# A change to a kernel

A Trainium2 kernel in raw Bass for eight cores. Each change is traced through the code before it is run; then its result is given, and at the end why.

## The inputs

The reference program's inputs, by name, type and shape, before any split over the cores:

~~~text
x: float32 [4, 512, 512]
ctx_1024: float32 [4, 512, 256]
fside_BxSx2_0: float32 [4, 512, 2]
L0_xattn_Wq: float32 [512, 512]
L0_xattn_Wkv: float32 [256, 1024]
L0_xattn_Wout: float32 [512, 512]
L0_xattn_bout: float32 [512]
L0_ffn_w1: float32 [2048, 512]
L0_ffn_w2: float32 [512, 2048]
L0_ffn_gamma: float32 [512]
~~~

## The kernel

This version passes the check below. Parts that the changes do not touch are left out, as marked.

~~~python
from contextlib import ExitStack
import math
import numpy as np
import concourse.bass as bass
from concourse import mybir
F32 = mybir.dt.float32
BF16 = mybir.dt.bfloat16
ALU = mybir.AluOpType
ACT = mybir.ActivationFunctionType
AX = mybir.AxisListType
CORES = 8
P = 128
B, N, DIM = 4, 512, 512
CTX = 256
HEADS, HD = 32, 16
HIDDEN = 2048
SHARES = CORES // B
KEYS = N
QUERIES = N // SHARES
SPAN = KEYS + QUERIES
KT, QT = KEYS // P, QUERIES // P
TILES = KT + QT
CH, CCH, HCH = DIM // P, CTX // P, HIDDEN // P
HPC = P // HD
GH = 4
GROUPS = HEADS // GH
SLOTS = GROUPS
PARTS, TERMS = 3, 6
Q_PART, K_PART = (0, 0, 0, 1, 1, 2), (0, 1, 2, 0, 1, 0)
ROWS = TERMS * HD
MROWS = 2 * GH
TWO_ONES = float(np.array([0x3F803F80], np.uint32).view(np.float32)[0])
A_TILES = GH * QT
PAIRED = 2
OCH = (GROUPS - PAIRED) // 2
COMPACT = 2
COMPACT_COLS = 2 * GH * QUERIES // P
W_LOADS = tuple(range(0, 8193, 1024)), (0, 2048, 5120, 8192)
SUM_PIECE = 1024
SUM_PIECES = CH * HIDDEN // SUM_PIECE
SUM1_SLOTS = {2: 3, 4: 4, 7: 5, 9: 6, 11: 7}
SUM2_SLOTS = {14: 0, 18: 1, 22: 5, 25: 6}
VECTOR_SUMS = (2, 3, 4, 7)
TOTAL_GROUP = 3
POOL_SECOND = 2
SIGNED = SUM_PIECES - POOL_SECOND
START_FILLERS = 11
QUARTERS = 4
QUARTER = HIDDEN // QUARTERS
QUANTIZED = ({"vector": (0,), "gpsimd": (1, 2, 3)}, {"vector": (0, 1), "gpsimd": (2, 3)})
SCALE = 1.0 / math.sqrt(HD)
FREQS = [float(np.float32(10000.0) ** np.float32(-i / 4)) for i in range(4)]
ROUND = 12582912.0
TWO_PI_HI = 6.28125
TWO_PI_LO = 2 * math.pi - TWO_PI_HI
PI_F32 = 3.1415925
LN_EPS = 1e-5
RMS_EPS = 1e-6
class Room:
    def __init__(self, free):
        self.free, self.at = free, 0
    def take(self, *shape):
        size = math.prod(shape)
        piece = self.free[:, self.at:self.at + size]
        self.at += size
        if len(shape) == 1:
            return piece
        names = "abcd"[:len(shape)]
        return piece.rearrange(f"p ({' '.join(names)}) -> p {' '.join(names)}", **dict(zip(names, shape)))
def build(nc, A):
    out_dram = nc.dram_tensor("out_dram", (OCH, 2 * GH, 2, HD, QUERIES), F32, kind="Internal").ap()
    inverse_dram = nc.dram_tensor("inverse_dram", (COMPACT, 2 * GH, QUERIES), F32, kind="Internal").ap()
    with ExitStack() as ctx:
        sb = lambda name, shape, dt=F32: ctx.enter_context(nc.sbuf_tensor(name, shape, dt))
        ps = lambda name, banks=1: ctx.enter_context(nc.psum_tensor(name, [P, banks * 512], F32))
        sem = nc.alloc_semaphore
        ident = sb("ident", [P, P])
        ident_bf = sb("ident_bf", [P, P], BF16)
        ones = sb("ones", [P, P])
        minus_half = sb("minus_half", [P, 1])
        minus_round = sb("minus_round", [P, 1])
        x_in = sb("x_in", [P, QT, DIM])
        w_raw = sb("w_raw", [P, 2, CH * HIDDEN])
        tern = sb("tern", [P, 2, CH * HIDDEN], BF16)
        shift = sb("shift", [P, PAIRED, P])
        row_picks = sb("row_picks", [P, GH, PAIRED])
        own_rows = sb("own_rows", [P, PAIRED])
        table_warmer = sb("table_warmer", [P, 2])
        wout = sb("wout", [P, OCH, DIM])
        wout_last = sb("wout_last", [P, DIM])
        o_last = sb("o_last", [P, QUERIES])
        inv_last = sb("inv_last", [P, QUERIES])
        q_t = sb("q_t", [P, SLOTS, GH, QUERIES], BF16)
        k_t = sb("k_t", [P, SLOTS, GH, KEYS], BF16)
        v = sb("v", [P, KT, HEADS, 2 * HD])
        weights = sb("weights", [P, KT, GH * QUERIES])
        selector = sb("selector", [P, GH])
        neg_max = sb("neg_max", [P, GROUPS, A_TILES, 2])
        neg_rest = sb("neg_rest", [P, A_TILES])
        neg_parts = sb("neg_parts", [P, GROUPS, QT, GH, 2], BF16)
        o_sb = sb("o_sb", [P, 3, QUERIES])
        filler = o_sb[:, 2, :].bitcast(BF16)
        o_t = sb("o_t", [P, OCH, QUERIES])
        sums_t = sb("sums_t", [P, OCH, QUERIES])
        compact = sb("compact", [P, COMPACT, COMPACT_COLS])
        stats = sb("stats", [P, QT, 6])
        mean_var = sb("mean_var", [P, QT, 2])
        var_eps = sb("var_eps", [P, QT])
        rstd = sb("rstd", [P, QT])
        bias = sb("bias", [P, DIM])
        gamma = sb("gamma", [P, DIM])
        h_largest = sb("h_largest", [P, QT, QUARTERS])
        w_sums1 = sb("w_sums1", [P, SUM_PIECES])
# ... lines 114 to 133 left out
        trig_t = table_room.take(2, SPAN)
        roped = Room(w_raw[:, 1, W_LOADS[1][1]:])
        parts = roped.take(2 * PARTS * SPAN // 2).bitcast(BF16).rearrange("p (u r t) -> p u r t", u=2, r=PARTS)
        rot = roped.take(3, SPAN)
        rot_b = roped.take(2, SPAN)
        rot_of = [rot[:, (0, 1, 0, 2)[c], :] for c in range(CH)]
        late = Room(w_raw[:, :, :].rearrange("p m c -> p (m c)"))
        stats3 = late.take(QT, 6)
        mean_var3 = late.take(QT, 2)
        power_in = late.take(QT)
        norm = late.take(QT)
        biggest = late.take(QT)
        limit = late.take(QT)
        floor = late.take(QT)
        to_int = late.take(QT)
        from_int = late.take(QT)
        h_biggest = late.take(QT)
        h_limit = late.take(QT)
        h_inv = late.take(QT)
        h_from_int = late.take(QT)
        x1 = late.take(QT, DIM)
        centered = late.take(QT, DIM)
        hidden = late.take(QT, HIDDEN)
        q_int = late.take(QT * DIM // 2).bitcast(BF16).rearrange("p (n c) -> p n c", n=QT)
        q_int_t = late.take(QT * DIM // 2).bitcast(BF16).rearrange("p (n c t) -> p n c t", n=QT, c=CH)
        h_int = late.take(QT * HIDDEN // 2).bitcast(BF16).rearrange("p (n c) -> p n c", n=QT)
        h_int_t = late.take(QT * HIDDEN // 2).bitcast(BF16).rearrange("p (n c t) -> p n c t", n=QT, c=HCH)
        y = late.take(QT, DIM)
        ps_a = [ps("ps_a0"), ps("ps_a1")]
        ps_b = [ps("ps_b0", 2), ps("ps_b1", 2)]
        ps_t = ps("ps_t")
        ps_o = ps("ps_o")
        pos_landed, ctx_landed, x_landed = sem("pos_landed"), sem("ctx_landed"), sem("x_landed")
        wk_landed, wq_landed = [[sem(f"{name}_landed{c}") for c in range(CH - 1)] for name in ("wk", "wq")]
        wv_landed, wout_landed, const_landed, gamma_landed = sem("wv_landed"), sem("wout_landed"), sem("const_landed"), sem("gamma_landed")
        w_landed = [[sem(f"w_landed{m}_{c}") for c in range(len(W_LOADS[m]) - 1)] for m in range(2)]
        pool_step, consts_made, chain = sem("pool_step"), sem("consts_made"), sem("chain")
        angles_done, sines, trig_spread, trig_turned, tables = sem("angles_done"), sem("sines"), sem("trig_spread"), sem("trig_turned"), sem("tables")
        var_done, rstd_done, xn_done, xn_turned, xt_done = sem("var_done"), sem("rstd_done"), sem("xn_done"), sem("xn_turned"), sem("xt_done")
        k_done, q_done, v_done, v_copied = sem("k_done"), sem("q_done"), sem("v_done"), sem("v_copied")
        k_roped, q_roped, added = sem("k_roped"), sem("q_roped"), sem("added")
        first_added, first_high, first_rest, first_mid, first_low = [[sem(f"{name}_{of}") for of in ("keys", "queries")]
                                                                     for name in ("first_added", "first_high", "first_rest", "first_mid", "first_low")]
# ... lines 177 to 187 left out
        b_done, exp_done, pv_done, o_copied = sem("b_done"), sem("exp_done"), sem("pv_done"), sem("o_copied")
        o_stored = [sem(f"o_stored{g}") for g in range(GROUPS)]
        o_landed = [sem(f"o_landed{c}") for c in range(OCH)]
        sums_landed, inverse_stored = [[sem(f"{name}{c}") for c in range(COMPACT)] for name in ("sums_landed", "inverse_stored")]
        compact_inverted = sem("compact_inverted")
        inverted, scaled, shift_made, sums_moved = sem("inverted"), sem("scaled"), sem("shift_made"), sem("sums_moved")
        inverted_last, scaled_last = sem("inverted_last"), sem("scaled_last")
        paired_masked, outputs_joined = sem("paired_masked"), sem("outputs_joined")
        rows_picked, rows_known = sem("rows_picked"), sem("rows_known")
        bias_added, wo_done, x1_copied, power_ready, powered = sem("bias_added"), sem("wo_done"), sem("x1_copied"), sem("power_ready"), sem("powered")
        centered_done, q_rounded, q_made, q_turned, q_copied = sem("centered_done"), sem("q_rounded"), sem("q_made"), sem("q_turned"), sem("q_copied")
        q_scaled, from_int_made, least_set = sem("q_scaled"), sem("from_int_made"), sem("least_set")
        h_done, gelu_done, h_scaled = sem("h_done"), sem("gelu_done"), sem("h_scaled")
        h_rounded = {engine: sem(f"h_rounded_{engine}") for engine in ("vector", "gpsimd")}
        h_made = [[sem(f"h_made{n}_{part}") for part in range(QUARTERS)] for n in range(QT)]
        h_turned, h_copied = sem("h_turned"), sem("h_copied")
        y_summed, y_done, y_stored = sem("y_summed"), sem("y_done"), sem("y_stored")
        term_rows = lambda term: slice(term, ROWS, TERMS)
        CHUNK_MOVED = 16 * 2 * TERMS
        v_bank = lambda kt: ps_t if kt == 0 else ps_o
        h_bank = lambda n, part: (ps_o, ps_t)[part % 2][:, 0:QUARTER // 2] if n == 0 else ps_b[part // 2][:, part % 2 * QUARTER:part % 2 * QUARTER + QUARTER // 2]
        quarters_by = lambda engine, n, part: sum(len(QUANTIZED[m][engine]) for m in range(n)) + QUANTIZED[n][engine].index(part) + 1
        xt_bank = lambda n: (ps_t[:, :], ps_b[1][:, KEYS:KEYS + DIM])[n]
        with nc.Block() as block:
            @block.sync
            def _(sp):
                def move_keys(c, part):
                    for term in range(TERMS):
                        if K_PART[term] == part:
                            sp.dma_start(k_t[term_rows(term), 2 * c:2 * c + 2, :, :].rearrange("d g h t -> d (g h) t"),
                                         parts[:, c % 2, part, 0:KEYS]).then_inc(qk_landed[c], 16)
                def move_queries(c, part):
                    for term in range(TERMS):
                        if Q_PART[term] == part:
                            sp.dma_start(q_t[term_rows(term), 2 * c:2 * c + 2, :, :].rearrange("d g h t -> d (g h) t"),
                                         parts[:, c % 2, part, KEYS:SPAN]).then_inc(qk_landed[c], 16)
                def load_projections(first, end):
                    for to, name, landed in ((wk, "wk", wk_landed), (wq, "wq", wq_landed)):
                        sp.dma_start(to[:, first:end, :, :], A[name][first:end].rearrange("c p i m -> p c i m")).then_inc(landed[first], 16)
                def copy_selectors(half):
                    first, end = ((1, GROUPS // 2), (GROUPS // 2, GROUPS))[half]
                    sp.wait_ge(first_selector, 1)
                    sp.dma_start(k_t[ROWS:ROWS + MROWS, first:end, :, :].rearrange("p s h k -> p s (h k)"),
                                 k_t[ROWS:ROWS + MROWS, 0, :, :].rearrange("p h k -> p (h k)").unsqueeze(1).broadcast_to([MROWS, end - first, GH * KEYS])
                                 ).then_inc(selectors[half], 16)
                def move_first(k, part):
                    sp.wait_ge((first_high, first_mid, first_low)[part][k], 1)
                    (move_keys, move_queries)[k](0, part)
                def move_part(c, part):
                    if part == 0:
                        sp.wait_ge(high_done, c)
                    elif part == 1:
                        sp.wait_ge(mid_done, c)
                    else:
                        sp.wait_ge(low_done[c], 1)
                    move_keys(c, part)
                    move_queries(c, part)
                def load_w(m, c):
                    first, end = W_LOADS[m][c], W_LOADS[m][c + 1]
                    at = P * (m * CH * HIDDEN + first)
                    sp.dma_start(w_raw[:, m, first:end], A["w"][at:at + P * (end - first)].rearrange("(p k) -> p k", p=P)).then_inc(w_landed[m][c], 16)
                def store_out(g):
                    sp.wait_ge(o_copied, g + 1)
                    sp.dma_start(out_dram[g // 2, GH * (g % 2):GH * (g % 2) + GH].rearrange("h e d t -> (h e d) t"), o_sb[:, g % 3, :]).then_inc(o_stored[g], 16)
                def load_sums(c):
                    for g in (2 * c, 2 * c + 1):
                        sp.wait_ge(o_stored[g], 16)
                    sp.dma_start(compact[:, c, :], out_dram[c, :, 1, 0, :].rearrange("h (a b) -> h a b", b=COMPACT_COLS)).then_inc(sums_landed[c], 16)
                    sp.dma_start(o_t[:, c, :], out_dram[c, :, 0, :, :]).then_inc(o_landed[c], 16)
                def store_inverse(c):
                    sp.wait_ge(compact_inverted, c + 1)
                    sp.dma_start(inverse_dram[c].rearrange("h (a b) -> (h a) b", b=COMPACT_COLS), compact[:, c, :]).then_inc(inverse_stored[c], 16)
                def spread_inverse(c):
                    sp.wait_ge(inverse_stored[c], 16)
                    sp.dma_start(sums_t[:, c, :], inverse_dram[c].unsqueeze(1).broadcast_to([2 * GH, HD, QUERIES])).then_inc(o_landed[c], 16)
                def load_out(c):
                    for g in (2 * c, 2 * c + 1):
                        sp.wait_ge(o_stored[g], 16)
                    for e, to in ((0, o_t), (1, sums_t)):
                        sp.dma_start(to[:, c, :], out_dram[c, :, e, :, :]).then_inc(o_landed[c], 16)
# ... lines 268 to 300 left out
                store_out(1)
                sp.dma_start(gamma[:, :], A["gamma"].partition_broadcast(P)).then_inc(gamma_landed, 16)
                store_out(2)
                load_sums(0)
# ... lines 305 to 320 left out
            def _(pe):
                def fill(bank):
                    pe.matmul(bank, filler[:, 0:P], filler[:, :], start=True, stop=True)
                def project_k(c):
                    if c == 0:
                        pe.wait_ge(ctx_landed, 16)
                    if c < CH - 1:
                        pe.wait_ge(wk_landed[c], 16)
                    if c >= 2:
                        pe.wait_ge(k_roped, c - 1)
                    for cc in range(CCH):
                        mm = pe.matmul(ps_b[c % 2][:, 0:KEYS], wk[:, c, cc, :], ctx_t[:, cc, :], start=(cc == 0), stop=(cc == CCH - 1))
                    mm.then_inc(k_done, 1)
                def project_q(c, rows=range(CH)):
                    if c == 0:
                        pe.wait_ge(xt_done, QT)
                    if c < CH - 1:
                        pe.wait_ge(wq_landed[c], 16)
                    if c >= 2:
                        pe.wait_ge(q_roped, c - 1)
                    for cc in rows:
                        mm = pe.matmul(ps_b[c % 2][:, KEYS:SPAN], wq[:, c, cc, :], x_t[:, cc, :], start=(cc == 0), stop=(cc == CH - 1))
                    if cc == CH - 1:
                        mm.then_inc(q_done, 1)
# ... lines 345 to 356 left out
                def turn_tables():
                    pe.wait_ge(consts_made, 1)
                    pe.wait_ge(trig_spread, 4)
                    for k in range(2):
                        for t in range(TILES):
                            to = ps_a[k][:, bass.ts(t, P)] if t < KT else ps_o[:, bass.ts(QT * k + t - KT, P)]
                            tr = pe.transpose(to, spread_trig[:, k, t, :], ident[:, :])
                    tr.then_inc(trig_turned, 1)
                def turn_x(n):
                    pe.wait_ge(xn_done, n + 1)
                    for c in range(CH):
                        tr = pe.transpose(xt_bank(n)[:, bass.ts(c, P)], xn[:, n, bass.ts(c, P)], ident[:, :])
                    tr.then_inc(xn_turned, 1)
                def logits_a(g, n):
                    if n == 0:
                        pe.wait_ge(qk_landed[g // 2], CHUNK_MOVED)
                    k = A_TILES * g + n
                    if k == 0:
                        pe.wait_ge(tables, 2)
                    if k >= 2:
                        pe.wait_ge(a_taken, k - 1)
                    h, t = n // QT, n % QT
                    pe.matmul(ps_a[k % 2][:, :], q_t[0:ROWS, g % SLOTS, h, bass.ts(t, P)], k_t[0:ROWS, g % SLOTS, h, :],
                              start=True, stop=True).then_inc(a_done, 1)
# ... lines 381 to 412 left out
                def values(g, kt):
                    if g == 0 and kt == 0:
                        pe.wait_ge(v_ones, 1)
                        pe.wait_ge(v_copied, KT)
                    if kt == 0 and g > 0:
                        pe.wait_ge(o_copied, g)
                    pe.wait_ge(exp_done, KT * g + kt + 1)
                    columns = v[:, kt, :, :].rearrange("p h d -> p (h d)")
                    for h in range(GH):
                        at = 2 * HD * (GH * g + h) - (HD if g == GROUPS - 1 else 0)
                        mm = pe.matmul(ps_o[bass.ts(h, 32), 0:QUERIES], columns[:, at:at + 2 * HD], weights[:, kt, bass.ts(h, QUERIES)],
                                       start=(kt == 0), stop=(kt == KT - 1), skip_group_check=True)
                    mm.then_inc(pv_done, 1)
                def move_sums(g):
                    which = g - (GROUPS - PAIRED)
                    if which == 0:
                        pe.wait_ge(shift_made, 1 + PAIRED)
                        pe.wait_ge(w_scaled, 2)
                    pe.wait_ge(o_copied, g + 1)
                    pe.matmul(ps_t[:, 0:QUERIES], shift[:, which, :], o_sb[:, g % 3, :], start=(which == 0), stop=(which == PAIRED - 1)).then_inc(sums_moved, 1)
                def sum_weights(m):
                    pe.wait_ge(w_total_in, m + 1)
                    pe.wait_ge(neg_copied, (TOTAL_GROUP + 1, GROUPS)[m])
                    pe.matmul(ps_t[:, 256 + m:257 + m], ones[:, :], w_sum[:, m:m + 1], start=True, stop=True, skip_group_check=True).then_inc(w_total, 1)
                def add_residual(n):
                    if n == 0:
                        pe.wait_ge(a_taken, A_TILES * GROUPS)
                    pe.wait_ge(bias_added, n + 1)
                    pe.matmul(ps_a[n][:, :], ident[:, :], x_in[:, n, :], start=True, stop=False)
                def project_out(n, c):
                    if n == 0 and c == 0:
                        pe.wait_ge(wout_landed, 32)
                    pe.wait_ge(scaled, c + 1)
                    pe.matmul(ps_a[n][:, :], o_t[:, c, bass.ts(n, P)], wout[:, c, :], start=False, stop=False)
                def project_last(n):
                    pe.wait_ge(scaled_last, n + 1)
                    pe.matmul(ps_a[n][:, :], o_last[:, bass.ts(n, P)], wout_last[:, :], start=False, stop=True).then_inc(wo_done, 1)
                def turn_q(n):
                    pe.wait_ge(q_made, n + 1)
                    rows = (ps_t, ps_o)[n][:, 0:DIM // 2].bitcast(BF16)
                    if n == 0:
                        pe.wait_ge(scaled_last, QT)
                    for c in range(CH):
                        tr = pe.transpose(rows[:, bass.ts(c, P)], q_int[:, n, bass.ts(c, P)], ident_bf[:, :])
                    tr.then_inc(q_turned, 1)
                def first_layer(n, part):
                    if n == 0 and part == 0:
                        pe.wait_ge(cut_made, SUM_PIECES)
                        pe.wait_ge(exp_done, KT * GROUPS)
                    pe.wait_ge(q_copied, n + 1)
                    if n > 0:
                        pe.wait_ge(gelu_done, QUARTERS * (n - 1) + part + 1)
# ... lines 465 to 469 left out
                def turn_h(n, part):
# ... lines 471 to 473 left out
                    elif part < 2:
                        pe.wait_ge(q_copied, QT)
                    else:
                        pe.wait_ge(h_copied, part - 1)
# ... lines 478 to 542 left out
                for g in range(1, GROUPS):
                    for kt in range(KT):
                        ahead, quarter = divmod(KT * g + 6 + kt, KT)
                        if ahead < GROUPS:
                            logits_a(ahead, 2 * quarter)
                        if (g, kt) != (1, 0):
                            logits_b(g, kt)
                        if ahead < GROUPS:
                            logits_a(ahead, 2 * quarter + 1)
                        if kt == 2 and g + 1 < GROUPS:
                            turn_max(g + 1)
                        if kt == 1 and g == TOTAL_GROUP:
                            sum_weights(0)
                        if kt == 1 and g == GROUPS - 1:
                            sum_weights(1)
                        if kt < 2 and g > 1:
                            values(g - 1, kt + 2)
                        if kt >= 2:
                            values(g, kt - 2)
                        if g == GROUPS - 2 and kt == 2:
                            add_residual(0)
                values(GROUPS - 1, KT - 2)
                move_sums(GROUPS - 2)
                values(GROUPS - 1, KT - 1)
                move_sums(GROUPS - 1)
                project_out(0, 0)
                project_out(0, 1)
                project_out(0, 2)
                project_last(0)
                add_residual(1)
                for c in range(OCH):
                    project_out(1, c)
                project_last(1)
                turn_q(0)
                for part in range(QUARTERS):
                    if part == QUARTERS - 1:
                        turn_q(1)
                    first_layer(0, part)
                for part in range(QUARTERS):
                    if part == QUARTERS - 1:
                        turn_h(0, 0)
                    first_layer(1, part)
                turn_h(0, 1)
                parts_of = [(n, part) for n in range(QT) for part in range(QUARTERS)]
                for at, (n, part) in enumerate(parts_of):
                    second_layer(n, part, range(1))
                    if 1 < at + 1 < len(parts_of):
# ... lines 590 to 592 left out
            def _(act):
                def sum_piece(c):
                    if c * SUM_PIECE in W_LOADS[0]:
                        act.wait_ge(w_landed[0][W_LOADS[0].index(c * SUM_PIECE)], 16)
                    if c > 0:
                        act.wait_ge(w_summed1, c)
                    act.activation(junk[:, 0:SUM_PIECE], w_raw[:, 0, bass.ts(c, SUM_PIECE)], ACT.Abs, accum_out=w_sums1[:, c:c + 1]).then_inc(w_summed1, 1)
                def sum_second(c):
                    act.wait_ge(w_landed[1][sum(c * SUM_PIECE >= end for end in W_LOADS[1][1:])], 16)
                    at = list(SUM2_SLOTS.values()).index(c)
                    if at == 0:
                        act.wait_ge(w_summed1, SUM_PIECES)
                    else:
                        act.wait_ge(w_summed2, at)
                    act.activation(junk[:, 0:SUM_PIECE], w_raw[:, 1, bass.ts(c, SUM_PIECE)], ACT.Abs, accum_out=w_sums2[:, c:c + 1]).then_inc(w_summed2, 1)
                def sign_piece(c):
                    act.wait_ge(w_rounded, SUM_PIECES + c - POOL_SECOND + 1)
                    cols = bass.ts(c, SUM_PIECE)
                    act.activation(tern[:, 1, cols], w_raw[:, 1, cols], ACT.Sign, bias=minus_round[:, 0:1]).then_inc(signs_made, 1)
                def copy_xt(n):
                    act.wait_ge(xn_turned, n + 1)
                    act.activation(x_t[:, :, bass.ts(n, P)], xt_bank(n).rearrange("p (c t) -> p c t", t=P), ACT.Copy).then_inc(xt_done, 1)
                def copy_v(kt):
                    act.wait_ge(v_done, kt + 1)
                    act.activation(v[:, kt, :, 0:HD], v_bank(kt)[:, :].rearrange("p (h d) -> p h d", d=HD), ACT.Copy).then_inc(v_copied, 1)
                def first_parts(k, cols, part):
                    act.wait_ge((first_added, first_rest)[part][k], 1)
                    act.activation(parts[:, 0, part, cols], rot[:, 0, cols], ACT.Copy).then_inc((first_high, first_mid)[part][k], 1)
                def high_second():
                    act.wait_ge(added, 1)
                    act.activation(parts[:, 1, 0, :], rot_of[1], ACT.Copy).then_inc(high_done, 1)
                def middle_second():
                    act.wait_ge(rest_done[1], 1)
                    act.activation(parts[:, 1, 1, :], rot_of[1], ACT.Copy).then_inc(mid_done, 1)
                def copy_max(g):
                    act.wait_ge(neg_turned, g + 1)
                    rows = ps_t[ROWS:ROWS + MROWS, 0:QUERIES // 2].bitcast(BF16)
                    act.activation(q_t[ROWS:ROWS + MROWS, g, :, :], rows.unsqueeze(1).broadcast_to([MROWS, GH, QUERIES]), ACT.Copy).then_inc(neg_copied, 1)
                def copy_out(g):
                    act.wait_ge(pv_done, KT * (g + 1))
                    if g >= 3:
                        act.wait_ge(o_stored[g - 3], 16)
                    act.activation(o_sb[:, g % 3, :], ps_o[:, 0:QUERIES], ACT.Copy).then_inc(o_copied, 1)
                def exponent(g, kt):
                    act.wait_ge(b_done, KT * g + kt + 1)
                    if g == 0 and kt == 2:
                        act.wait_ge(q_roped, CH)
                    if g > 0:
                        act.wait_ge(pv_done, KT * (g - 1) + kt + 1)
                    act.activation(weights[:, kt, :], ps_b[kt % 2][:, :], ACT.Exp, scale=SCALE).then_inc(exp_done, 1)
                def copy_q(n):
                    act.wait_ge(q_turned, n + 1)
                    act.activation(q_int_t[:, n, :, :].rearrange("p c t -> p (c t)"), (ps_t, ps_o)[n][:, 0:DIM // 2].bitcast(BF16), ACT.Copy).then_inc(q_copied, 1)
                def gelu(n, part):
                    act.wait_ge(h_done, QUARTERS * n + part + 1)
                    act.wait_ge(from_int_made, n + 1)
                    act.activation(hidden[:, n, bass.ts(part, QUARTER)], ps_b[part // 2][:, bass.ts(part % 2, QUARTER)], ACT.Gelu, scale=from_int[:, n:n + 1]).then_inc(gelu_done, 1)
                def copy_x1(n):
                    act.wait_ge(centered_done, n + 1)
                    act.activation(x1[:, n, :], ps_a[n][:, :], ACT.Copy).then_inc(x1_copied, 1)
                def copy_h(n, part):
                    act.wait_ge(h_turned, QUARTERS * n + part + 1)
                    act.activation(h_int_t[:, n, bass.ts(part, QUARTER // P), :].rearrange("p c t -> p (c t)"), h_bank(n, part).bitcast(BF16), ACT.Copy).then_inc(h_copied, 1)
# ... lines 656 to 662 left out
                for k in range(2):
                    act.activation(trig_t[:, k, 0:KEYS], ps_a[k][:, :], ACT.Copy).then_inc(tables, 1)
                act.activation(trig_t[:, :, KEYS:SPAN], ps_o[:, :].rearrange("p (k t) -> p k t", k=2), ACT.Copy).then_inc(tables, 1)
                for n in range(QT):
                    copy_xt(n)
# ... lines 668 to 718 left out
            def _(dve):
                count = [0]
                def chained(ins):
                    count[0] += 1
                    ins.then_inc(chain, 1)
                    dve.wait_ge(chain, count[0])
                flat = lambda t: t.rearrange("p a t f -> p (a t f)")
                def angles():
# ... lines 727 to 737 left out
                    chained(dve.scalar_tensor_tensor(flat(angle), flat(turns), -TWO_PI_LO, flat(angle), ALU.mult, ALU.add))
                    dve.tensor_scalar(flat(angle), flat(angle), PI_F32, -PI_F32, ALU.min, ALU.max).then_inc(angles_done, 1)
                def spread_tables():
                    dve.wait_ge(sines, 1)
                    rows = spread_trig.rearrange("p k t (e f h) -> p k t e f h", e=2, h=HPC)
                    for k in range(2):
                        for e in range(2):
                            dve.tensor_scalar(rows[:, k, :, e, :, :], trig[:, k, :, :].unsqueeze(3).broadcast_to([P, TILES, 8, HPC]),
                                              -1.0 if (k, e) == (0, 0) else 1.0, None, ALU.mult).then_inc(trig_spread, 1)
                def layernorm_stats(n):
                    dve.wait_ge(x_landed, 16)
                    chained(dve.bn_stats(stats[:, n, :], x_in[:, n, :]))
                    chained(dve.bn_aggr(mean_var[:, n, :], stats[:, n, :]))
                    dve.tensor_scalar(var_eps[:, n:n + 1], mean_var[:, n, 1:2], LN_EPS, None, ALU.add).then_inc(var_done, 1)
                def layernorm(n):
                    dve.wait_ge(rstd_done, n + 1)
                    dve.tensor_scalar(xn[:, n, :], x_in[:, n, :], mean_var[:, n, 0:1], rstd[:, n:n + 1], ALU.subtract, ALU.mult).then_inc(xn_done, 1)
                def rotate(c, at, width, source_done, done):
                    u, cols = c % 2, slice(at, at + width)
                    dve.wait_ge(source_done, c + 1)
                    dve.tensor_tensor(rot_of[c][:, cols], ps_b[u][:, cols], trig_t[:, 1, cols], ALU.mult)
                    for e in range(2):
                        to, other = slice(64 * e, 64 * e + 64), slice(64 - 64 * e, 128 - 64 * e)
                        ins = dve.tensor_tensor(rot_b[to, u, cols], ps_b[u][other, cols], trig_t[to, 0, cols], ALU.mult)
                    ins.then_inc(done, 1)
                def rotate_k(c):
                    if c == 2:
                        for of in range(2):
                            dve.wait_ge(first_low[of], 1)
                    if c == 3:
                        dve.wait_ge(added, 1)
                    rotate(c, 0, KEYS, k_done, k_roped)
                def rotate_q(c):
                    rotate(c, KEYS, QUERIES, q_done, q_roped)
                def first_sum(k, cols):
                    dve.wait_ge((k_roped, q_roped)[k], 1)
                    dve.tensor_tensor(rot[:, 0, cols], rot[:, 0, cols], rot_b[:, 0, cols], ALU.add).then_inc(first_added[k], 1)
                def first_remainder():
                    dve.wait_ge(first_high[0], 1)
                    dve.tensor_tensor(rot[:, 0, 0:KEYS], rot[:, 0, 0:KEYS], parts[:, 0, 0, 0:KEYS], ALU.subtract).then_inc(first_rest[0], 1)
                def first_lowest():
                    dve.wait_ge(first_mid[0], 1)
                    dve.tensor_tensor(parts[:, 0, 2, 0:KEYS], rot[:, 0, 0:KEYS], parts[:, 0, 1, 0:KEYS], ALU.subtract).then_inc(first_low[0], 1)
                def take_max(g, n):
                    k = A_TILES * g + n
                    dve.wait_ge(a_done, k + 1)
                    dve.tensor_reduce(neg_max[:, g, n, 0:1], ps_a[k % 2][:, :], AX.X, ALU.max, negate=True).then_inc(a_taken, 1)
                def maxima(g, e):
                    return neg_max[:, g, :, e].rearrange("p (h t) -> p h t", h=GH)
                def max_part(g, e):
                    return neg_parts[:, g, :, :, e].rearrange("p t h -> p h t")
                def split_high(g):
                    dve.wait_ge(a_taken, A_TILES * (g + 1))
                    dve.tensor_reduce(max_part(g, 0), maxima(g, 0).unsqueeze(3), AX.X, ALU.max).then_inc(neg_high, 1)
                def split_low(g):
                    dve.wait_ge(neg_high, 3 * g + 1)
                    dve.tensor_reduce(maxima(g, 1), max_part(g, 0).unsqueeze(3), AX.X, ALU.max, negate=True).then_inc(neg_high, 1)
                    dve.wait_ge(neg_high, 3 * g + 2)
                    dve.tensor_reduce(neg_rest[:, :], neg_max[:, g, :, :], AX.X, ALU.add).then_inc(neg_high, 1)
                    dve.wait_ge(neg_high, 3 * g + 3)
                    dve.tensor_reduce(max_part(g, 1), neg_rest.rearrange("p (h t e) -> p h t e", h=GH, e=1), AX.X, ALU.max).then_inc(neg_ready, 1)
                def sum_second(c):
                    dve.wait_ge(w_landed[1][sum(c * SUM_PIECE >= end for end in W_LOADS[1][1:])], 16)
                    dve.tensor_reduce(w_sums2[:, c:c + 1], w_raw[:, 1, bass.ts(c, SUM_PIECE)], AX.X, ALU.add, apply_absolute_value=True).then_inc(vector_summed, 1)
                def add_sums(m):
                    if m == 0:
                        dve.wait_ge(w_summed1, SUM_PIECES)
                    else:
                        dve.wait_ge(w_summed2, len(SUM2_SLOTS))
                        dve.wait_ge(vector_summed, len(VECTOR_SUMS))
                    dve.tensor_reduce(w_sum[:, m:m + 1], (w_sums1, w_sums2)[m][:, :], AX.X, ALU.add).then_inc(w_total_in, 1)
                def scale_weights(m):
                    dve.wait_ge(w_total, m + 1)
                    chained(dve.tensor_scalar(w_mean[:, m:m + 1], ps_t[:, 256 + m:257 + m], 1.0 / (DIM * HIDDEN), 1e-5, ALU.mult, ALU.max))
                    dve.reciprocal(w_scale[:, m:m + 1], w_mean[:, m:m + 1]).then_inc(w_scaled, 1)
                def invert(c, t):
                    dve.wait_ge(o_landed[c], 32)
                    dve.reciprocal(sums_t[:, c, bass.ts(t, P)], sums_t[:, c, bass.ts(t, P)]).then_inc(inverted, 1)
                def invert_compact(c):
                    dve.wait_ge(sums_landed[c], 16)
                    dve.reciprocal(compact[:, c, :], compact[:, c, :]).then_inc(compact_inverted, 1)
                def scale(c):
                    if c < COMPACT:
                        dve.wait_ge(o_landed[c], 32)
                    else:
                        dve.wait_ge(inverted, QT)
                    dve.tensor_tensor(o_t[:, c, :], o_t[:, c, :], sums_t[:, c, :], ALU.mult).then_inc(scaled, 1)
                def pick_rows():
                    dve.wait_ge(rows_picked, 3)
                    dve.tensor_reduce(own_rows[:, :], row_picks.rearrange("p h e -> p e h"), AX.X, ALU.max).then_inc(rows_known, 1)
                def mask_paired():
                    dve.wait_ge(o_copied, GROUPS - 1)
                    dve.wait_ge(rows_known, 1)
                    dve.tensor_scalar(o_last[:, :], o_sb[:, (GROUPS - 2) % 3, :], own_rows[:, 0:1], None, ALU.mult).then_inc(paired_masked, 1)
                def join_outputs(n):
                    tokens = bass.ts(n, P)
                    if n == 0:
                        dve.wait_ge(o_copied, GROUPS)
                        dve.wait_ge(paired_masked, 1)
                    dve.scalar_tensor_tensor(o_last[:, tokens], o_sb[:, (GROUPS - 1) % 3, tokens], own_rows[:, 1:2], o_last[:, tokens], ALU.mult, ALU.add).then_inc(outputs_joined, 1)
                def invert_last(n):
                    tokens = bass.ts(n, P)
                    dve.wait_ge(sums_moved, PAIRED)
                    dve.reciprocal(inv_last[:, tokens], ps_t[:, tokens]).then_inc(inverted_last, 1)
                def scale_last(n):
                    tokens = bass.ts(n, P)
                    dve.wait_ge(inverted_last, n + 1)
                    dve.wait_ge(outputs_joined, n + 1)
                    dve.tensor_tensor(o_last[:, tokens], o_last[:, tokens], inv_last[:, tokens], ALU.mult).then_inc(scaled_last, 1)
                def normalize(n):
                    dve.wait_ge(wo_done, n + 1)
                    chained(dve.bn_stats(stats3[:, n, :], ps_a[n][:, :]))
                    dve.bn_aggr(mean_var3[:, n, :], stats3[:, n, :]).then_inc(power_ready, 1)
                    dve.wait_ge(power_ready, n + 1)
                    dve.wait_ge(gamma_landed, 16)
                    dve.scalar_tensor_tensor(centered[:, n, :], ps_a[n][:, :], mean_var3[:, n, 0:1], gamma[:, :], ALU.subtract, ALU.mult).then_inc(centered_done, 1)
                    dve.wait_ge(centered_done, n + 1)
                    chained(dve.tensor_reduce(biggest[:, n:n + 1], centered[:, n, :], AX.X, ALU.max, apply_absolute_value=True))
                    dve.wait_ge(powered, 3 * n + 3)
                    chained(dve.tensor_scalar(limit[:, n:n + 1], biggest[:, n:n + 1], floor[:, n:n + 1], 1 / 127.0, ALU.max, ALU.mult))
                    dve.reciprocal(to_int[:, n:n + 1], limit[:, n:n + 1]).then_inc(q_scaled, 1)
                    dve.wait_ge(q_scaled, n + 1)
                    dve.tensor_scalar(centered[:, n, :], centered[:, n, :], to_int[:, n:n + 1], ROUND, ALU.mult, ALU.add).then_inc(q_rounded, 1)
                    dve.wait_ge(q_rounded, n + 1)
                    dve.tensor_scalar(q_int[:, n, :], centered[:, n, :], ROUND, None, ALU.subtract).then_inc(q_made, 1)
                    dve.tensor_scalar(from_int[:, n:n + 1], limit[:, n:n + 1], norm[:, n:n + 1], w_mean[:, 0:1], ALU.mult, ALU.mult).then_inc(from_int_made, 1)
                def quantize_h(n):
                    for part in range(QUARTERS - 1):
                        dve.wait_ge(gelu_done, QUARTERS * n + part + 1)
                        largest = dve.tensor_reduce(h_largest[:, n, part:part + 1], hidden[:, n, bass.ts(part, QUARTER)], AX.X, ALU.max, apply_absolute_value=True)
                    chained(largest)
                    dve.wait_ge(least_set, 1)
                    dve.tensor_reduce(h_biggest[:, n:n + 1], h_largest[:, n, :], AX.X, ALU.max)
                    dve.wait_ge(gelu_done, QUARTERS * (n + 1))
                    chained(dve.tensor_reduce(h_limit[:, n:n + 1], hidden[:, n, bass.ts(QUARTERS - 1, QUARTER)], AX.X, ALU.max, apply_absolute_value=True))
                    chained(dve.tensor_scalar(h_limit[:, n:n + 1], h_limit[:, n:n + 1], h_biggest[:, n:n + 1], 1 / 127.0, ALU.max, ALU.mult))
                    dve.reciprocal(h_inv[:, n:n + 1], h_limit[:, n:n + 1]).then_inc(h_scaled, 1)
                    dve.wait_ge(h_scaled, n + 1)
                    for part in QUANTIZED[n]["vector"]:
                        piece = hidden[:, n, bass.ts(part, QUARTER)]
                        dve.tensor_scalar(piece, piece, h_inv[:, n:n + 1], ROUND, ALU.mult, ALU.add).then_inc(h_rounded["vector"], 1)
                        dve.wait_ge(h_rounded["vector"], quarters_by("vector", n, part))
                        dve.tensor_scalar(h_int[:, n, bass.ts(part, QUARTER)], piece, ROUND, None, ALU.subtract).then_inc(h_made[n][part], 1)
                    chained(dve.tensor_scalar(h_from_int[:, n:n + 1], h_limit[:, n:n + 1], w_mean[:, 1:2], None, ALU.mult))
                def finish(n):
                    dve.wait_ge(y_summed, n + 1)
                    dve.wait_ge(x1_copied, n + 1)
                    dve.scalar_tensor_tensor(y[:, n, :], ps_a[n][:, :], h_from_int[:, n:n + 1], x1[:, n, :], ALU.mult, ALU.add).then_inc(y_done, 1)
                dve.memset(o_sb[:, 2, :], 0.0).then_inc(filler_made, 1)
                dve.memset(h_largest[:, :, QUARTERS - 1:QUARTERS], 1e-5).then_inc(least_set, 1)
                angles()
# ... lines 889 to 922 left out
                            scale_weights(0)
                        if g == 5 and n == 3:
                            invert_compact(1)
                    if g + 2 < GROUPS:
                        split_high(g + 2)
                        split_low(g + 2)
                    if g == 1:
                        pick_rows()
                    if g == 3:
                        invert_compact(0)
                scale(0)
                for c in VECTOR_SUMS:
                    sum_second(c)
                add_sums(1)
                scale(1)
                scale_weights(1)
                for t in range(QT):
                    invert(OCH - 1, t)
                scale(OCH - 1)
                mask_paired()
                for n in range(QT):
                    if n == 0:
                        join_outputs(n)
                    invert_last(n)
                    if n > 0:
                        join_outputs(n)
                    scale_last(n)
                dve.wait_ge(cut_made, SUM_PIECES)
                for n in range(QT):
                    normalize(n)
                dve.wait_ge(cut_made, SUM_PIECES + POOL_SECOND)
                for n in range(QT):
                    quantize_h(n)
                for n in range(QT):
                    finish(n)
            @block.gpsimd
            def _(pool):
                def inverse_root(n):
                    pool.wait_ge(var_done, n + 1)
                    pool.tensor_tensor(rstd[:, n:n + 1], var_eps[:, n:n + 1], minus_half[:, :], ALU.pow).then_inc(rstd_done, 1)
                def add(c):
                    pool.wait_ge(k_roped, c + 1)
                    pool.wait_ge(q_roped, c + 1)
                    pool.tensor_tensor(rot_of[c], rot_of[c], rot_b[:, c % 2, :], ALU.add).then_inc(added, 1)
                def first_queries():
                    cols = slice(KEYS, SPAN)
                    pool.wait_ge(first_high[1], 1)
                    pool.tensor_tensor(rot[:, 0, cols], rot[:, 0, cols], parts[:, 0, 0, cols], ALU.subtract).then_inc(first_rest[1], 1)
                    pool.wait_ge(first_mid[1], 1)
                    pool.tensor_tensor(parts[:, 0, 2, cols], rot[:, 0, cols], parts[:, 0, 1, cols], ALU.subtract).then_inc(first_low[1], 1)
                def rest(c):
                    pool.wait_ge(high_done, c)
                    pool.tensor_tensor(rot_of[c], rot_of[c], parts[:, c % 2, 0, :], ALU.subtract).then_inc(rest_done[c], 1)
                def high(c):
                    pool.wait_ge(added, c)
                    pool.wait_ge(qk_landed[c - 2], CHUNK_MOVED)
                    pool.tensor_scalar(parts[:, c % 2, 0, :], rot_of[c], 1.0, 1.0, ALU.mult, ALU.mult).then_inc(high_done, 1)
                def middle(c):
                    pool.wait_ge(rest_done[c], 1)
                    pool.tensor_scalar(parts[:, c % 2, 1, :], rot_of[c], 1.0, 1.0, ALU.mult, ALU.mult).then_inc(mid_done, 1)
                def low(c):
                    pool.wait_ge(mid_done, c)
                    pool.tensor_tensor(parts[:, c % 2, 2, :], rot_of[c], parts[:, c % 2, 1, :], ALU.subtract).then_inc(low_done[c], 1)
                def round_piece(m, c):
                    if (m, c) == (0, 0):
                        pool.wait_ge(w_scaled, 1)
                    piece = w_raw[:, m, bass.ts(c, SUM_PIECE)]
                    pool.tensor_scalar(piece, piece, w_scale[:, m:m + 1], ROUND, ALU.mult, ALU.add).then_inc(w_rounded, 1)
                def whole_piece(m, c):
                    if (m, c) == (0, 0):
                        pool.wait_ge(q_done, CH)
                        pool.wait_ge(v_done, KT)
                    if (m, c) == (1, 0):
                        pool.wait_ge(w_summed2, len(SUM2_SLOTS))
                    pool.wait_ge(w_rounded, c + 1 if m == 0 else SUM_PIECES + SIGNED + c + 1)
                    pool.tensor_scalar(tern[:, m, bass.ts(c, SUM_PIECE)], w_raw[:, m, bass.ts(c, SUM_PIECE)], -ROUND, 1.0, ALU.add, ALU.mult).then_inc(pieces_whole, 1)
                def cut_piece(m, c):
                    pool.wait_ge(pieces_whole, SUM_PIECES * m + c + 1)
                    piece = tern[:, m, bass.ts(c, SUM_PIECE)]
                    pool.tensor_scalar(piece, piece, 1.0, -1.0, ALU.min, ALU.max).then_inc(cut_made, 1)
                def add_bias(n):
                    pool.wait_ge(const_landed, 16)
                    pool.tensor_tensor(x_in[:, n, :], x_in[:, n, :], bias[:, :], ALU.add).then_inc(bias_added, 1)
                def power(n):
                    pool.wait_ge(power_ready, n + 1)
                    pool.tensor_scalar(power_in[:, n:n + 1], mean_var3[:, n, 1:2], 1.0 + RMS_EPS, RMS_EPS * LN_EPS, ALU.mult, ALU.add).then_inc(powered, 1)
                    pool.wait_ge(powered, 3 * n + 1)
                    pool.tensor_tensor(norm[:, n:n + 1], power_in[:, n:n + 1], minus_half[:, :], ALU.pow).then_inc(powered, 1)
                    pool.wait_ge(powered, 3 * n + 2)
                    pool.tensor_scalar(floor[:, n:n + 1], power_in[:, n:n + 1], norm[:, n:n + 1], 1e-5, ALU.mult, ALU.mult).then_inc(powered, 1)
                def make_h(n, part):
                    pool.wait_ge(h_scaled, n + 1)
                    piece = hidden[:, n, bass.ts(part, QUARTER)]
                    pool.tensor_scalar(piece, piece, h_inv[:, n:n + 1], ROUND, ALU.mult, ALU.add).then_inc(h_rounded["gpsimd"], 1)
                    pool.wait_ge(h_rounded["gpsimd"], quarters_by("gpsimd", n, part))
                    pool.tensor_scalar(h_int[:, n, bass.ts(part, QUARTER)], piece, -ROUND, 1.0, ALU.add, ALU.mult).then_inc(h_made[n][part], 1)
                pool.memset(minus_half[:, :], -0.5).then_inc(pool_step, 1)
                pool.memset(ident[:, :], 0.0).then_inc(pool_step, 1)
                pool.memset(minus_round[:, :], -ROUND).then_inc(pool_step, 1)
                pool.wait_ge(pool_step, 2)
                pool.affine_select(out=ident[:, :], in_=ident[:, :], compare_op=ALU.not_equal, fill=1.0, base=0,
                                   pattern=[[-1, P]], channel_multiplier=1).then_inc(consts_made, 1)
                pool.wait_ge(consts_made, 1)
                pool.tensor_scalar(ident_bf[:, :], ident[:, :], 1.0, None, ALU.mult).then_inc(consts_made, 1)
                own = selector[:, :]
                pool.memset(own, 1.0).then_inc(selector_made, 1)
# ... lines 1029 to 1078 left out
INPUTS = ("x", "ctx_t", "pos", "wq", "wk", "wv", "wout", "wout_last", "bout", "w", "gamma")
def kernel(x, ctx_1024, fside_BxSx2_0, L0_xattn_Wq, L0_xattn_Wkv, L0_xattn_Wout, L0_xattn_bout,
# ... lines 1081 to 1090 left out
    both = [rows(np.asarray(L0_ffn_w1).T, CH).reshape(P, -1), rows(np.asarray(L0_ffn_w2).T, HCH).reshape(P, -1)]
# ... lines 1092 to 1103 left out
    for core in range(CORES):
# ... lines 1105 to 1112 left out
    A = {name: nc.dram_tensor("in_" + name, in_maps[0]["in_" + name].shape, F32, kind="ExternalInput").ap() for name in INPUTS}
    A["out"] = nc.dram_tensor("out", (QT, P, DIM), F32, kind="ExternalOutput").ap()
# ... lines 1115 to 1118 left out
~~~

## The check

Each version is built for the chip and then run in the instruction-level simulator with its race detector on. The run must end, and the outputs must be finite and agree with the reference within bounds. A version can fail by a data race, a semaphore race, a deadlock, NaN or inf, wrong values, a read of memory that it has not written, or a refusal by the build. The simulator fills memory that was never written with NaN and refuses most reads of bytes that still belong to an earlier tile.

## Change 1, to the kernel above

~~~diff
--- before.py
+++ after.py
@@ -89,7 +89,6 @@
         wout = sb("wout", [P, OCH, DIM])
         wout_last = sb("wout_last", [P, DIM])
         o_last = sb("o_last", [P, QUERIES])
-        inv_last = sb("inv_last", [P, QUERIES])
         q_t = sb("q_t", [P, SLOTS, GH, QUERIES], BF16)
         k_t = sb("k_t", [P, SLOTS, GH, KEYS], BF16)
         v = sb("v", [P, KT, HEADS, 2 * HD])
@@ -152,7 +151,6 @@
         h_inv = late.take(QT)
         h_from_int = late.take(QT)
         x1 = late.take(QT, DIM)
-        centered = late.take(QT, DIM)
         hidden = late.take(QT, HIDDEN)
         q_int = late.take(QT * DIM // 2).bitcast(BF16).rearrange("p (n c) -> p n c", n=QT)
         q_int_t = late.take(QT * DIM // 2).bitcast(BF16).rearrange("p (n c t) -> p n c t", n=QT, c=CH)
@@ -207,6 +205,7 @@
         v_bank = lambda kt: ps_t if kt == 0 else ps_o
         h_bank = lambda n, part: (ps_o, ps_t)[part % 2][:, 0:QUARTER // 2] if n == 0 else ps_b[part // 2][:, part % 2 * QUARTER:part % 2 * QUARTER + QUARTER // 2]
         quarters_by = lambda engine, n, part: sum(len(QUANTIZED[m][engine]) for m in range(n)) + QUANTIZED[n][engine].index(part) + 1
+        centered = (ps_o[:, :], ps_t[:, :])
         xt_bank = lambda n: (ps_t[:, :], ps_b[1][:, KEYS:KEYS + DIM])[n]
         with nc.Block() as block:
             @block.sync
@@ -561,11 +560,12 @@
                             values(g, kt - 2)
                         if g == GROUPS - 2 and kt == 2:
                             add_residual(0)
+                        if g == GROUPS - 2 and kt == 3:
+                            project_out(0, 0)
                 values(GROUPS - 1, KT - 2)
                 move_sums(GROUPS - 2)
                 values(GROUPS - 1, KT - 1)
                 move_sums(GROUPS - 1)
-                project_out(0, 0)
                 project_out(0, 1)
                 project_out(0, 2)
                 project_last(0)
@@ -834,32 +834,34 @@
                     if n == 0:
                         dve.wait_ge(o_copied, GROUPS)
                         dve.wait_ge(paired_masked, 1)
-                    dve.scalar_tensor_tensor(o_last[:, tokens], o_sb[:, (GROUPS - 1) % 3, tokens], own_rows[:, 1:2], o_last[:, tokens], ALU.mult, ALU.add).then_inc(outputs_joined, 1)
+                    dve.scalar_tensor_tensor(o_last[:, tokens], ps_o[:, tokens], own_rows[:, 1:2], o_last[:, tokens], ALU.mult, ALU.add).then_inc(outputs_joined, 1)
                 def invert_last(n):
                     tokens = bass.ts(n, P)
                     dve.wait_ge(sums_moved, PAIRED)
-                    dve.reciprocal(inv_last[:, tokens], ps_t[:, tokens]).then_inc(inverted_last, 1)
+                    dve.reciprocal(ps_t[:, tokens], ps_t[:, tokens]).then_inc(inverted_last, 1)
                 def scale_last(n):
                     tokens = bass.ts(n, P)
                     dve.wait_ge(inverted_last, n + 1)
                     dve.wait_ge(outputs_joined, n + 1)
-                    dve.tensor_tensor(o_last[:, tokens], o_last[:, tokens], inv_last[:, tokens], ALU.mult).then_inc(scaled_last, 1)
+                    dve.tensor_tensor(o_last[:, tokens], ps_t[:, tokens], o_last[:, tokens], ALU.mult).then_inc(scaled_last, 1)
                 def normalize(n):
                     dve.wait_ge(wo_done, n + 1)
                     chained(dve.bn_stats(stats3[:, n, :], ps_a[n][:, :]))
                     dve.bn_aggr(mean_var3[:, n, :], stats3[:, n, :]).then_inc(power_ready, 1)
                     dve.wait_ge(power_ready, n + 1)
                     dve.wait_ge(gamma_landed, 16)
-                    dve.scalar_tensor_tensor(centered[:, n, :], ps_a[n][:, :], mean_var3[:, n, 0:1], gamma[:, :], ALU.subtract, ALU.mult).then_inc(centered_done, 1)
+                    if n > 0:
+                        dve.wait_ge(q_copied, n)
+                    dve.scalar_tensor_tensor(centered[n], ps_a[n][:, :], mean_var3[:, n, 0:1], gamma[:, :], ALU.subtract, ALU.mult).then_inc(centered_done, 1)
                     dve.wait_ge(centered_done, n + 1)
-                    chained(dve.tensor_reduce(biggest[:, n:n + 1], centered[:, n, :], AX.X, ALU.max, apply_absolute_value=True))
+                    chained(dve.tensor_reduce(biggest[:, n:n + 1], centered[n], AX.X, ALU.max, apply_absolute_value=True))
                     dve.wait_ge(powered, 3 * n + 3)
                     chained(dve.tensor_scalar(limit[:, n:n + 1], biggest[:, n:n + 1], floor[:, n:n + 1], 1 / 127.0, ALU.max, ALU.mult))
                     dve.reciprocal(to_int[:, n:n + 1], limit[:, n:n + 1]).then_inc(q_scaled, 1)
                     dve.wait_ge(q_scaled, n + 1)
-                    dve.tensor_scalar(centered[:, n, :], centered[:, n, :], to_int[:, n:n + 1], ROUND, ALU.mult, ALU.add).then_inc(q_rounded, 1)
+                    dve.tensor_scalar(centered[n], centered[n], to_int[:, n:n + 1], ROUND, ALU.mult, ALU.add).then_inc(q_rounded, 1)
                     dve.wait_ge(q_rounded, n + 1)
-                    dve.tensor_scalar(q_int[:, n, :], centered[:, n, :], ROUND, None, ALU.subtract).then_inc(q_made, 1)
+                    dve.tensor_scalar(q_int[:, n, :], centered[n], ROUND, None, ALU.subtract).then_inc(q_made, 1)
                     dve.tensor_scalar(from_int[:, n:n + 1], limit[:, n:n + 1], norm[:, n:n + 1], w_mean[:, 0:1], ALU.mult, ALU.mult).then_inc(from_int_made, 1)
                 def quantize_h(n):
                     for part in range(QUARTERS - 1):
@@ -941,11 +943,9 @@
                 scale(OCH - 1)
                 mask_paired()
                 for n in range(QT):
-                    if n == 0:
-                        join_outputs(n)
+                    join_outputs(n)
+                for n in range(QT):
                     invert_last(n)
-                    if n > 0:
-                        join_outputs(n)
                     scale_last(n)
                 dve.wait_ge(cut_made, SUM_PIECES)
                 for n in range(QT):
~~~

### Trace

1. The diff, in order.
 - `inv_last` goes from SBUF.
 - `centered` leaves `late`, so later pieces move down 1024 words. It returns as `(ps_o, ps_t)`, one full bank per token tile.
 - `project_out(0, 0)` moves from after the loop to g = 6, kt = 3 (`wout_landed`, `scaled`, `ps_a[0]`).
 - `join_outputs` reads `ps_o` in place of `o_sb` slot 1.
 - `invert_last` writes `ps_t` in place, and `scale_last` multiplies `ps_t` by `o_last`.
 - `normalize` uses `centered[n]` and waits `q_copied >= n` for n > 0.
 - The tail runs both joins first, then invert and scale per n.

2. `inv_last`: both printed users are rewritten. SBUF shrinks, so no space sum is needed.

3. New places in `late` (words). The small pieces take 12 + 4 + 22 = 38, and `x1` is 38–1062. `hidden` is now 1062–5158 (was from 2086), `q_int` 5158–5670, `q_int_t` 5670–6182, `h_int` 6182–8230, `h_int_t` 8230–10278, `y` 10278–11302. `w_raw[:, 0]` ends at 8192. Can a write land on weights still being read?
 - `hidden`, `q_int` and `q_int_t` lie wholly in `w_raw[:, 0]`. DVE passes `dve.wait_ge(cut_made, SUM_PIECES)` before `normalize`, and `first_layer` waits the same 8 before any `h_done`. Each cut follows the `whole_piece` that read the raw words.
 - `h_int` crosses 8192 by 38 words into piece 0 of matrix 1. Its DVE and Pool writers follow `h_scaled`, which follows `cut_made` 10, so Pool's pieces 0 and 1 are consumed.
 - `h_int_t` ends 38 words into piece 2 (10240–11263), which ACT reads in `sign_piece`. ACT also writes `h_int_t`. The call order on ACT is left out, but the old span 9254–11302 already covered all of piece 2 and reached piece 3, so the overlap shrinks.
 - `y` now lies in pieces 2 and 3, written by DVE after `y_summed`. That sum contracts over all of `tern[:, 1]`, including the signs made from those pieces. The wait on `signs_made` is left out; it has to precede the sum for any correct product.

4. Could `project_out(0, 0)` inside the loop stop PE for ever? At g = 6, kt = 0 and 1, `divmod(30, 4)` and `divmod(31, 4)` give group 7, quarters 2 and 3, so every `logits_a` is issued. At kt = 2 `add_residual(0)` waits `a_taken` 64. At kt = 3 PE waits `wout_landed` 32 and `scaled` 1.
 - `scale(0)` comes just after DVE's group loop and waits `o_landed[0]` 32: 16 from `load_sums(0)`, 16 from `spread_inverse(0)`.
 - Those need `o_stored` 0 and 1 and `invert_compact(0)`, which DVE issues at g = 3.
 - `invert_compact(1)` at g = 5 needs groups 2 and 3 stored, so `o_copied` 4.
 - PE has issued `values(5, 3)` at g = 6, kt = 1, so `o_copied` 6 is reachable. Stored groups end at 5 (`OCH` = 3), so no store in that layout needs `o_copied` 7.
 The middle of the sync queue, with the `wout` load, is left out; nothing printed there needs PE past this point.

5. Is the accumulation in `ps_a[0]` intact? `add_residual(0)` has `start=True`, then `project_out(0, 0)` adds with `start=False`. The work between these two goes to `ps_b` and `ps_o`. The PSUM page clears `has_written` only within the bank of a `first_mm` matmul, so the partial sum survives. DVE has finished `ps_a[0]` at `a_taken` 64.

6. `join_outputs` on `ps_o`: `o_copied` 8 means values(7, 3) and ACT's copy have finished, so neither PE nor ACT is in that bank. The copied columns 0:256 are the same fp32 numbers. Operands are one PSUM tensor, one SBUF tensor and a pointer scalar, within the one-PSUM-input limit of the PSUM page. `o_last` was written under `paired_masked`. The second join needs no new wait, because DVE already passed both.

7. `invert_last` overwrites `ps_t[:, tokens]` after `sums_moved` 2. The output is fp32, legal for VectorE in PSUM. `scale_last` waits `inverted_last` n + 1 and takes one PSUM and one SBUF input. The total at column 256 is already consumed: `move_sums` waits `w_scaled` 2. PE next writes `ps_t` in `turn_q(0)`, behind `scaled_last` 2. This closes.

8. `centered[0]` in `ps_o`. Readers before it are ACT's last copy and the joins, the latter waited for through `outputs_joined` 2. The next PE writer is `turn_q(1)`, behind `q_made` 2, which follows every DVE read of `centered[0]`. All in-place steps keep their semaphore waits. ACT's `copy_x1` reads `ps_a[n]`, another bank, after `centered_done`.

9. `centered[1]` in `ps_t`. `turn_q(0)` writes 256 words of `ps_t` and `copy_q(0)` reads them; DVE then waits `q_copied` 1 before its write. The next PE writer there is `turn_h(0, 1)`, queued after `turn_q(1)` has passed `q_made` 2, and `part < 2` also requires `q_copied` 2. No two engines meet in the bank on these lines.

10. Does the new wait close a cycle? DVE at n = 1 needs `copy_q(0)`, which needs `turn_q(0)`, which needs `q_made` 1 and, earlier on PE, `project_last(1)` with `scaled_last` 2. Both precede `normalize(1)` on DVE. `from_int_made` 1 is also issued before it, so a gelu of tile 0 cannot block on `from_int_made`, and Pool's `power(1)` needs only `power_ready`, incremented before the new wait. A danger remains: `copy_x1(1)` waits `centered_done` 2, so ACT must call `copy_q(0)` before it. The ACT call order is left out. PE runs three quarters of tile 0 before `turn_q(1)`, which fits an early `copy_q(0)` but does not prove it.

11. `q_copied` has one incrementing engine, and nothing printed clears it, so `>= 1` can only mean tile 0.

12. Weighing. The riskiest new access is the write of `centered[1]` into `ps_t`, closed by `dve.wait_ge(q_copied, n)`. The moved `project_out(0, 0)` is reachable through `scale(0)`, and the shifted regions stay behind the cut waits. No printed line fails; the remaining risk is a deadlock through unseen ACT or sync order. The forecast is a pass.

Verdict before the run: it passes the check (chance of passing: 80 in 100).

### Result

The version passed the check. It also gave the right result on a Trainium2 chip.

## Why change 1 passed

A near version failed with a data race:

~~~text
PsumBankConflict: PSUM bank conflict (core 0): DVE READ(ps_o) and the earlier Activation READ(ps_o) both use PSUM bank 7, partitions 0-31, and nothing orders them: the earlier instruction is Activation instruction #78 and engine DVE is only synchronized with Activation instructions through #77.
Prior Instruction I-1181 : ACT Activation wait:S[o_stored4]>=16 out=[dt.float32@o_sb_set+256:[[768, 128], [1, 256]]] in=[dt.float32@ps_o_set:[[512, 128], [1, 256]], 0, 1, 0] func=ActivationFunctionType.Copy  update:S[o_copied]++1
[cut]
~~~

From that version to this one:

~~~diff
--- before.py
+++ after.py
@@ -833,5 +833,5 @@
                     tokens = bass.ts(n, P)
                     if n == 0:
-                        dve.wait_ge(pv_done, KT * GROUPS)
+                        dve.wait_ge(o_copied, GROUPS)
                         dve.wait_ge(paired_masked, 1)
                     dve.scalar_tensor_tensor(o_last[:, tokens], ps_o[:, tokens], own_rows[:, 1:2], o_last[:, tokens], ALU.mult, ALU.add).then_inc(outputs_joined, 1)
~~~

`join_outputs` is the place that the near version breaks: it now reads `ps_o[:, tokens]`, the bank that `copy_out(7)` reads on ScalarE. `dve.wait_ge(o_copied, GROUPS)` keeps it right, since count 8 arrives only when the eighth copy is done.

The near version waited `pv_done`, `KT * GROUPS` = 32, there. `copy_out(7)` waits for the same 32 and for `o_stored[4]`, so nothing puts the join behind the copy. Its run names the pair: I-1181 waits `o_stored4` and writes `o_sb` at offset 256, slot 7 % 3 = 1, so it is `copy_out(7)`; the other access is a DVE read of `ps_o`, bank 7. "Only synchronized … through #77" fits the `pv_done` wait itself: PE's `values(7, 3)` waited for `exp_done` 32, so DVE is ordered behind ACT's `exponent(7, 3)`, which would be the instruction just before the copy (likely).

The deciding rule comes from the message and the Trainium skill's PSUM page: two engines on one bank and quadrant must be ordered, reads against reads included. The page measured ScalarE-read with VectorE-read colliding on trn2, mostly with wrong data; no chip run of the near version is printed.

In the kernel before the change, the join read `o_sb`, so that wait guarded ACT's write of `o_sb`; now the join no longer reads `o_sb`, and the wait guards the bank instead.

The trace in hindsight. The forecast was right. Step 6 decided it: "neither PE nor ACT is in that bank" is the order the near version lacked, closed there by `o_copied` 8. Step 12 ranks the `ps_t` write behind `q_copied` as riskier; the printed near run concerns `ps_o` instead.

The recount agrees: 38 small words, `y` ending at 11302, `divmod(30, 4)` = (7, 2), `a_taken` 64.

Steps 3, 4, 9 and 10 leave points on left-out lines: the wait on `signs_made`, the sync order with the `wout` load, the first branch of `turn_h`, and whether `copy_q(0)` precedes `copy_x1(1)` on ACT. The simulator pass settles these for that run: no deadlock and no race reported. The chip run gave the right result.

To carry over. When a VectorE read moves from an SBUF copy to the PSUM bank that ScalarE copied from, check that it waits for the copy to complete, and not merely for the matmuls that release both readers.
